# A change to a kernel

A Trainium2 kernel in raw Bass. Each change is traced through the code before it is run; then its result is given, and at the end why.

## The inputs

From the reference program:

~~~python
kernel_name = 'mk_decoder_preln_d1_seqx_r4_6d44ad'
~~~

The reference program's inputs, by name, type and shape:

~~~text
x: float32 [8, 512, 512]
ctx_1024: float32 [8, 64, 256]
mask_BxS2_bf1: bool [8, 64]
L0_attn_Wq: float32 [16, 512, 32]
L0_attn_bq: float32 [16, 32]
L0_attn_Wk: float32 [16, 512, 32]
L0_attn_bk: float32 [16, 32]
L0_attn_Wv: float32 [16, 512, 32]
L0_attn_bv: float32 [16, 32]
L0_attn_Wo: float32 [512, 512]
L0_attn_bo: float32 [512]
L0_xattn_Wq: float32 [512, 2048]
L0_xattn_Wk: float32 [256, 1024]
L0_xattn_Wv: float32 [256, 1024]
L0_xattn_Wo: float32 [2048, 512]
L0_ffn_A: float32 [8, 64, 512]
L0_ffn_Bw: float32 [8, 512, 64]
L0_ffn_Wg: float32 [8, 512]
~~~

## The kernel

This version passes the check below. Parts that the changes do not touch are left out, as marked.

~~~python
import concourse.bass as bass
from concourse import mybir
from concourse.alu_op_type import AluOpType as ALU
from contextlib import ExitStack
F32 = mybir.dt.float32
F32R = mybir.dt.float32r
F16 = mybir.dt.float16
BF16 = mybir.dt.bfloat16
U8 = mybir.dt.uint8
ACT = mybir.ActivationFunctionType
AX = mybir.AxisListType.X
P = 128
B, T, D = 8, 512, 512
TT = T // P
KT = D // P
H, HD = 16, D // 16
QUADS = H * HD // P
HQ = H // QUADS
XH, XG, XD = 16, 8, 128
S = 64
DC = 256
CT = DC // P
E, R = 8, 64
# ... lines 24 to 28 left out
def product(nc, out, lhs, rhs, start, stop):
    pairs = [(lhs[0], rhs[0]), (lhs[0], rhs[1]), (lhs[1], rhs[0])]
    for n, (a, b) in enumerate(pairs):
        last = nc.tensor.matmul(out, a, b, start=start and n == 0, stop=stop and n == 2)
    return last
def wait_all(engine, *waits):
# ... lines 35 to 41 stand in the diff
    COLS = KV + 2 * HH * D
    USES, BANKS = 2 + HH * KT + BP * HH, 6
    assert USES % BANKS == 0
    BS = B * S
    with ExitStack() as ctx:
        def sb(name, shape, dt):
            return ctx.enter_context(nc.sbuf_tensor("c_" + name, shape, dt))
        def sem(name):
            return ctx.enter_context(nc.semaphore("c_" + name))
        c_raw = sb("c_raw", [P, CT, BS], F32)
        c_hi, c_lo = (sb(f"c_{n}", [P, CT, BS], F32R) for n in ("hi", "lo"))
        w_raw = sb("w_raw", [P, 2, COLS], F32)
        w_hi, w_lo = (sb(f"w_{n}", [P, 2, COLS], F32R) for n in ("hi", "lo"))
        kv_hi, kv_lo = (sb(f"kv_{n}", [P, 2, 2, BS], F32R) for n in ("hi", "lo"))
        ws_raw = sb("ws_raw", [P, 2, 4 * D], F32)
        ws_hi, ws_lo = self_split
        stats = sb("stats", [P, TT, 6], F32)
        moments = sb("moments", [P, TT, 2], F32)
        var_eps, rstd, minus_half = (sb(n, [P, TT], F32) for n in ("var_eps", "rstd", "minus_half"))
        m_out = sb("m_out", [P, B, KT, HH, S], F32)
        bank = [ctx.enter_context(nc.psum_tensor(f"c_bank{n}", [P, 512], F32)) for n in range(BANKS)]
# ... lines 63 to 73 left out
        x_loaded, stats_ready, moments_ready, var_ready = sem("x_loaded"), sem("stats_ready"), sem("moments_ready"), sem("var_ready")
# ... lines 75 to 83 left out
        def _(sp):
            sp.dma_start(c_raw[:, :, :], ctx_t).then_inc(ctx_loaded, 16)
            sp.dma_start(w_raw[:, 0, 0:KV], w_group[0, :, 0:KV]).then_inc(kv0_loaded, 16)
            sp.dma_start(w_raw[:, 0, KV:], w_group[0, :, KV:]).then_inc(w_loaded[0], 16)
            def load_self(k):
                sp.dma_start(ws_raw[:, k % 2, :], w_self[:, k, :]).then_inc(ws_loaded[k % 2], 16)
# ... lines 90 to 96 stand in the diff
                wait_all(sp, (m_by_act, n * 4 + 4), (m_by_dve, n * 4 + 4))
                sp.dma_start(m_dram[:, :, bass.ds(n, 1), :].rearrange("b p g m -> p b (g m)"),
                             m_out[:, :, :, :, :].rearrange("p b t h s -> p b (t h s)")).then_inc(m_stored, 16)
                wait_all(sp, (vw_by_act, n * 4 + 4), (vw_by_dve, n * 4 + 4))
                rows = vw_dram[:, :, bass.ds(n, 1), :].rearrange("(bp b2) (h s) g e -> b2 h s bp (g e)", b2=2, h=HH)
                for b2 in range(2):
                    for h in range(HH):
                        sp.dma_start(rows[b2, h], vw_out[b2 * S:(b2 + 1) * S, :, h, :]).then_inc(vw_stored, 16)
            sp.sem_inc(m_stored, 16)
            sp.sem_inc(vw_stored, 64)
# ... lines 107 to 179 left out
        def _(dve):
# ... lines 181 to 192 left out
            def group(n, par, self_tile=None):
# ... lines 194 to 206 left out
                dve.wait_ge(vw_stored, n * 64 + 64)
                for u in range(3 + HH * KT, USES, 2):
                    bp, h = divmod(u - 2 - HH * KT, HH)
                    dve.wait_ge(bank_full, n * USES + u + 1)
                    nc.vector.tensor_copy(vw_out[:, bp, h, :], bank[u % BANKS][:, :]).then_inc(vw_by_dve, 1)
            with dve.Fori(0, XG // 2 - 1) as i:
                for par in range(2):
# ... lines 214 to 220 stand in the diff
            dve.wait_ge(moments_ready, TT)
            nc.vector.tensor_scalar(var_eps[:, :], moments[:, :, 1], EPS, None, ALU.add).then_inc(var_ready, 1)
# ... lines 223 to 229 stand in the diff
        def _(pe):
            pe.wait_ge(ctx_lo_ready, 1)
            def group(n, par, first):
                if first:
# ... lines 234 to 236 left out
                def drained(u):
                    before, m = (u - BANKS, n) if u >= BANKS else (u - BANKS + USES, n - 1)
                    if u < BANKS and first:
                        return
                    if before < 2:
                        pe.wait_ge(kv_lo_ready, m * 2 + before + 1)
                    elif before < 2 + HH * KT:
                        pe.wait_ge((m_by_act, m_by_dve)[before % 2], m * 4 + (before - 2) // 2 + 1)
                    else:
                        pe.wait_ge((vw_by_act, vw_by_dve)[before % 2], m * 4 + (before - 2 - HH * KT) // 2 + 1)
# ... lines 247 to 271 left out
def units_of_batch():
    out = []
    for q in range(QUADS):
        for i in range(TT):
            step = max(1, TT // (i + 1)) if i < 2 else 1
            step = min(step, HQ)
            for j in range(0, HQ, step):
# ... lines 279 to 308 stand in the diff
        def pb(name):
            return ctx.enter_context(nc.psum_tensor("a_" + name, [P, 512], F32))
        def sem(name):
            return ctx.enter_context(nc.semaphore("a_" + name))
        w_hi, w_lo = self_split
        bias = sb("bias", [P, 3, QUADS], F32)
        bias_q = sb("bias_q", [P, QUADS], F32)
        bo_all = sb("bo_all", [P, D], F32)
        ident_bf = sb("ident_bf", [P, P], BF16)
        causal = sb("causal", [P, P], F32)
        causal_bf = sb("causal_bf", [P, P], BF16)
        minus_half = sb("minus_half", [P, TT], F32)
        x_res = sb("x_res", [P, TT, D], F32)
        stats = sb("stats", [P, TT, 6], F32)
        moments = sb("moments", [P, TT, 2], F32)
        beat = sb("beat", [P, TT], F32)
        var_eps = sb("var_eps", [P, TT], F32)
        rstd = sb("rstd", [P, TT], F32)
        xt_hi, xt_lo = (sb(f"xt_{n}", [P, KT, T], F32R) for n in ("hi", "lo"))
        yt_hi, yt_lo = (sb(f"yt_{n}", [P, QUADS, T], F32R) for n in ("hi", "lo"))
        qk = [sb(f"qk{n}", [P, 4, T], F32R) for n in range(2)]
        Q_LO, Q_HI, K_HI, K_LO = range(4)
        stack = [sb(f"stack{n}", [3 * HD, 2, HQ, T], F32R) for n in range(2)]
        v_rest = sb("v_rest", [P, 2, D], F32)
        v = sb("v", [P, TT, H, 3, HD], BF16)
# ... lines 334 to 340 stand in the diff
        gemm = [pb(f"gemm{n}") for n in range(2)]
        score = [pb(f"score{n}") for n in range(2)]
        turned = [pb(f"turned{n}") for n in range(2)]
        out_y = [pb(f"out_y{n}") for n in range(2)]
        small_loaded, consts_pool, consts_ready = sem("small_loaded"), sem("consts_pool"), sem("consts_ready")
        x_loaded, x_res_loaded, x_res_ready = sem("x_loaded"), sem("x_res_loaded"), sem("x_res_ready")
        var_ready, rstd_ready, xn_ready = sem("var_ready"), sem("rstd_ready"), sem("xn_ready")
        gemm_full, gemm_drained = sem("gemm_full"), sem("gemm_drained")
# ... lines 349 to 351 left out
        v1_ready, v2_ready, v_ready = sem("v1_ready"), sem("v2_ready"), sem("v_ready")
        score_full, max_ready, probs_ready = sem("score_full"), sem("max_ready"), sem("probs_ready")
        turned_full, pt_hi_ready, pt_ready = sem("turned_full"), sem("pt_hi_ready"), sem("pt_ready")
        y_full, y_summed, y_ready = sem("y_full"), sem("y_summed"), sem("y_ready")
        yt_hi_ready = sem("yt_hi_ready")
        x1_stored = sem("x1_stored")
# ... lines 358 to 452 stand in the diff
            nc.gpsimd.memset(minus_half[:, :], -0.5).then_inc(consts_pool, 1)
            pool.wait_ge(consts_pool, 2)
            nc.gpsimd.affine_select(out=causal[:, :], in_=causal[:, :], compare_op=ALU.is_ge, fill=MASKED,
                                    base=0, pattern=[[-1, P]], channel_multiplier=1).then_inc(consts_pool, 1)
            pool.wait_ge(small_loaded, 32)
            def reciprocal_deviation(b):
                pool.wait_ge(var_ready, b)
                nc.gpsimd.tensor_tensor(rstd[:, :], var_eps[:, :], minus_half[:, :], ALU.pow).then_inc(rstd_ready, 1)
# ... lines 461 to 469 stand in the diff
                                            y_sum[:, g % 2, :].rearrange("p (h d) -> p h d", h=HQ),
                                            y_rec[:, g % 2, :].unsqueeze(2).to_broadcast([P, HQ, HD]),
                                            ALU.mult).then_inc(y_ready, 1)
# ... lines 473 to 554 stand in the diff
                nc.vector.bn_aggr(moments[:, t, :], stats[:, t, :]).then_inc(moments_ready, 1)
            def ln_variance(b):
                dve.wait_ge(moments_ready, 2 * TT * b)
# ... lines 558 to 573 stand in the diff
                    q, part = divmod(n, 2)
                    dve.wait_ge(qk_hi_ready, (b * QUADS + q) * 2 + part + 1)
                    ins = nc.vector.scalar_tensor_tensor(qk[q % 2][:, (Q_LO, K_LO)[part], :], bank[:, :],
                                                         bias_q[:, q:q + 1] if part == 0 else bias[:, 1, q:q + 1],
# ... lines 578 to 670 stand in the diff
                elif kind == "v":
                    half, pair = divmod(n, 2)
                    t, k4 = divmod(k, KT)
                    col, tok = WV + half * D // 2, (pair * 2 + t) * P
# ... lines 675 to 748 stand in the diff
    PAIRS = HS // P
    MW = XG * KT * 2 * S
    assert MW == XG * D and MW == KT * 2 * D
    def neighbour(b, t, d):
        bb, tt = b + (t + d) // TT, (t + d) % TT
        if isinstance(b, int) and not 0 <= bb < B:
            return None
        return bb, tt, bb * TT + tt
    with ExitStack() as ctx:
        def sb(name, shape, dt):
            return ctx.enter_context(nc.sbuf_tensor("b_" + name, shape, dt))
        def pb(name, shape=(P, 512)):
            return ctx.enter_context(nc.psum_tensor("b_" + name, list(shape), F32))
        def sem(name):
            return ctx.enter_context(nc.semaphore("b_" + name))
        vw_raw = sb("vw_raw", [P, MW], F32)
        m_hi, m_lo = ([sb(f"m{p}_{n}", [P, MW], F32R) for p in range(2)] for n in ("hi", "lo"))
        vw_hi, vw_lo = (sb(f"vw_{n}", [P, MW], F32R) for n in ("hi", "lo"))
        we_hi, we_lo = (sb(f"we_{n}", [P, KT, 2 * D], F32R) for n in ("hi", "lo"))
        wg_raw = sb("wg_raw", [P, KT, E], F32)
        wg = sb("wg", [P, KT, 2, E], F32R)
        ident = sb("ident", [P, P], F32)
# ... lines 771 to 781 left out
        xt2_hi, xt2_lo = (sb(f"xt2_{n}", [P, KT, P], F32R) for n in ("hi", "lo"))
        xt3_hi, xt3_lo = (sb(f"xt3_{n}", [P, KT, P], F32R) for n in ("hi", "lo"))
        row_max = sb("row_max", [P, XH], F32)
# ... lines 785 to 787 left out
        probs = sb("probs", [P, XH, S], F32)
        pt_hi, pt_lo = (sb(f"pt_{n}", [P, PAIRS, P], F32R) for n in ("hi", "lo"))
# ... lines 790 to 800 left out
        ht_hi, ht_lo = (sb(f"ht_{n}", [P, KT, P], F32R) for n in ("hi", "lo"))
        turn = [pb(f"turn{n}") for n in range(3)]
        score = pb("score", (P, 2, 512))
# ... lines 804 to 817 left out
        stats_ready = {k: sem(f"stats{k}_ready") for k in (2, 3)}
# ... lines 819 to 821 left out
        xn_ready = {k: sem(f"xn{k}_ready") for k in (2, 3)}
# ... lines 823 to 825 left out
        pt_full, pt_hi_ready, pt_ready = sem("pt_full"), sem("pt_hi_ready"), sem("pt_ready")
        score_full, masked, max_ready, shifted, exp_ready = sem("score_full"), sem("masked"), sem("max_ready"), sem("shifted"), sem("exp_ready")
        sum_ready, inv_ready, scale_ready, probs_ready = sem("sum_ready"), sem("inv_ready"), sem("scale_ready"), sem("probs_ready")
# ... lines 829 to 1252 left out
def build(nc, x, mask, w_group, ctx_t, w_self, bias_self, bo, w_experts, w_gate, out):
    m_dram = nc.dram_tensor("m_dram", [B, P, XG, KT * 2 * S], F32, kind="Internal").ap()
    vw_dram = nc.dram_tensor("vw_dram", [B, P, XG, D], F32, kind="Internal").ap()
    x1_dram = nc.dram_tensor("x1_dram", [B, T, D], F32, kind="Internal").ap()
    with ExitStack() as ctx:
        shared = ctx.enter_context(nc.sbuf_tensor("shared", [P, XG * D], F32))
# ... lines 1259 to 1269 stand in the diff
    import numpy as np
    import concourse.bacc as bacc
    from concourse.bass_utils import run_bass_kernel_spmd
    def rows(a):
        return a.reshape(-1, P, a.shape[-1]).transpose(1, 0, 2)
    heads = [np.asarray(w).transpose(1, 0, 2).reshape(D, H * HD) for w in (L0_attn_Wq, L0_attn_Wk, L0_attn_Wv)]
    w_self = rows(np.concatenate(heads + [np.asarray(L0_attn_Wo)], axis=1))
    bias_self = np.stack([np.asarray(v).reshape(QUADS, P).T for v in (L0_attn_bq, L0_attn_bk, L0_attn_bv)], axis=1)
# ... lines 1278 to 1280 left out
    w_group = np.concatenate([wk, wv, wq, wo], axis=2)
    ctx_t = rows(np.asarray(ctx_1024).reshape(B * S, DC).T)
# ... lines 1283 to 1295 left out
~~~

## The check

Each version is built for the chip and then run in the instruction-level simulator with its race detector on. The run must end, and the outputs must be finite and agree with the reference within bounds. A version can fail by a data race, a semaphore race, a deadlock, NaN or inf, wrong values, a read of memory that it has not written, or a refusal by the build. The simulator fills memory that was never written with NaN and refuses most reads of bytes that still belong to an earlier tile.

## Change 1, to the kernel above

~~~diff
--- before.py
+++ after.py
@@ -35,7 +35,7 @@
     values = [v if isinstance(v, int) else engine.snap(v) for _, v in waits]
     for (sem, _), v in zip(waits, values):
         engine.wait_ge(sem, v)
-def cross_products(nc, w_group, ctx_t, m_dram, vw_dram, w_self, self_split, x, x_in, xn, ident, vw_out, vw_stored):
+def cross_products(nc, w_group, ctx_t, m_dram, vw_dram, w_self, self_split, x, xn, ident, vw_out, vw_stored):
     HH = XH // XG
     BP = B // 2
     KV = 2 * CT * XD
@@ -90,7 +90,7 @@
             load_self(0)
             sp.dma_start(w_raw[:, 1, :], w_group[1]).then_inc(w_loaded[1], 16)
             load_self(1)
-            sp.dma_start(x_in[:, :, :], x[0].rearrange("(t p) c -> p t c", p=P)).then_inc(x_loaded, 16)
+            sp.dma_start(xn[:, :, :], x[0].rearrange("(t p) c -> p t c", p=P)).then_inc(x_loaded, 16)
             sp.wait_ge(ws_lo_ready, 2)
             load_self(2)
             def store(n, par):
@@ -214,7 +214,7 @@
                     group(i * 2 + par, par)
             dve.wait_ge(x_loaded, 16)
             for t in range(TT):
-                nc.vector.bn_stats(stats[:, t, :], x_in[:, t, :]).then_inc(stats_ready, 1)
+                nc.vector.bn_stats(stats[:, t, :], xn[:, t, :]).then_inc(stats_ready, 1)
             dve.wait_ge(stats_ready, TT)
             for t in range(TT):
                 nc.vector.bn_aggr(moments[:, t, :], stats[:, t, :]).then_inc(moments_ready, 1)
@@ -223,7 +223,7 @@
             group(XG - 2, 0, 1)
             dve.wait_ge(rstd_ready, 1)
             for t in range(TT):
-                nc.vector.tensor_scalar(xn[:, t, :], x_in[:, t, :], moments[:, t, 0:1], rstd[:, t:t + 1], ALU.subtract, ALU.mult)
+                nc.vector.tensor_scalar(xn[:, t, :], xn[:, t, :], moments[:, t, 0:1], rstd[:, t:t + 1], ALU.subtract, ALU.mult)
             group(XG - 1, 1, 2)
             split_self(3)
         @block.tensor
@@ -279,30 +279,49 @@
                 out.append((q, i, list(range(j, j + step))))
     return out
 STEPS = {"xt": 1, "yt": 1, "qk": KT, "v": 2 * KT, "o": KT}
-def beside_units(uses):
-    units = len(units_of_batch()) // 2
-    passes = {"xt": 8, "yt": 8, "qk": 3, "v": 1.5, "o": 3}
-    steps = [(kind, n, k) for kind, n in uses for k in range(STEPS[kind])]
-    out, done, total = [[] for _ in range(units)], 0, sum(passes[kind] for kind, _, _ in steps)
-    unit, completed = 0, -1
-    for kind, n, k in steps:
-        unit = max(unit, int(done / total * (units - 1)))
-        if k == STEPS[kind] - 1:
-            unit = max(unit, completed + 1)
-            completed = unit
-        out[unit].append((kind, n, k))
-        done += passes[kind]
-    assert not out[-1]
+LENGTH = {"xt": 2, "yt": 2, "qk": 3, "v": 1.5, "o": 3}
+def beside_pairs(uses, pairs, front):
+    out, filled = [[] for _ in range(pairs)], []
+    rest = sum(LENGTH[kind] * STEPS[kind] for _, kind, _ in uses[front:])
+    done, pair = 0, 0
+    for at, (b, kind, n) in enumerate(uses):
+        for k in range(STEPS[kind]):
+            if at < front:
+                pair = at
+            else:
+                pair = max(pair, front + int(done / rest * (pairs - front)), filled[at - 2] + 1 if at > 1 else 0)
+                done += LENGTH[kind]
+            out[pair].append(((b, kind, n), k))
+        filled.append(pair)
     return out
-def self_attention(nc, x, self_split, bias_self, bo, x1_dram, x_in, xn, ident, vw_stored, m_dram, m_raw):
+def self_attention(nc, x, self_split, bias_self, bo, x1_dram, xn, ident, vw_stored, m_dram, m_raw):
     UNITS = units_of_batch()
     NU = len(UNITS)
     PQ = NU // QUADS
-    HU = NU // 2
+    NP = NU // 2
     GROUPS = QUADS * TT
     V3 = 3 * HD
     WQ, WK, WV, WO = (n * D for n in range(4))
     ENDS = [q * TT + i if heads[-1] == HQ - 1 else None for q, i, heads in UNITS]
+    AHEAD = [(0, "xt", k) for k in range(KT)] + [(0, *u) for u in (("qk", 0), ("qk", 1), ("v", 0), ("v", 1), ("qk", 2))]
+    def early(b):
+        ends = [(b - 1, "yt", 3)] + [(b - 1, "o", t) for t in range(TT)]
+        return [(b, *u) for u in (("qk", 3), ("v", 2), ("v", 3), ("qk", 4), ("qk", 5))] + (ends if b else [])
+    def late(b):
+        more = b + 1 < B
+        uses = [(b, "qk", 6), (b, "qk", 7)] + [(b + 1, "xt", k) for k in range(KT)] * more
+        uses += [(b + 1, "qk", 0), (b + 1, "qk", 1)] * more + [(b, "yt", 0), (b, "yt", 1)]
+        return uses + [(b + 1, "v", 0), (b + 1, "v", 1), (b + 1, "qk", 2)] * more + [(b, "yt", 2)]
+    LAST = [(B - 1, "yt", 3)] + [(B - 1, "o", t) for t in range(TT)]
+    BESIDE = [steps for b in range(B) for steps in (*beside_pairs(early(b), NP // 2, 1), *beside_pairs(late(b), NP // 2, 2))]
+    USES = AHEAD + [use for b in range(B) for use in early(b) + late(b)] + LAST
+    NUMBER = {use: u for u, use in enumerate(USES)}
+    FILLED = [[use for use, k in steps if k == STEPS[use[1]] - 1] for steps in BESIDE]
+    def pairs_filling(use):
+        return [g for g, uses in enumerate(FILLED) if use in uses][0]
+    for b in range(B):
+        assert all(2 * (pairs_filling((b, "qk", n)) + 2) >= b * NU + (n // 2 - 1) * PQ for n in (5, 7))
+        assert all(pairs_filling((b, "v", n)) >= b * NP + 1 for n in (2, 3))
     with ExitStack() as ctx:
         def sb(name, shape, dt):
             return ctx.enter_context(nc.sbuf_tensor("a_" + name, shape, dt))
@@ -334,7 +353,7 @@
         neg_max = sb("neg_max", [P, GROUPS * HQ], F32)
         sums = sb("sums", [P, GROUPS * HQ], F32)
         probs = sb("probs", [P, 2, T], F32)
-        pt_hi, pt_lo = (sb(f"pt_{n}", [P, 2, T], F16) for n in ("hi", "lo"))
+        pt_hi, pt_lo = (sb(f"pt_{n}", [P, 4, T], F16) for n in ("hi", "lo"))
         y_sum = sb("y_sum", [P, 2, P], F32)
         y_rec = sb("y_rec", [P, 2, HQ], F32)
         y = sb("y", [P, TT, D], F32)
@@ -358,95 +377,61 @@
         stats_ready, moments_ready = sem("stats_ready"), sem("moments_ready")
         m_loaded = sem("m_loaded")
         block = ctx.enter_context(nc.Block())
-        LATE = ([("xt", k) for k in range(KT)] + [("yt", 0), ("yt", 1), ("qk", 0), ("qk", 1), ("v", 0), ("v", 1),
-                                                  ("yt", 2), ("qk", 2), ("qk", 3)])
-        EARLY = [("v", 2), ("v", 3), ("yt", 3), ("qk", 4), ("qk", 5)] + [("o", t) for t in range(TT)] + [("qk", 6), ("qk", 7)]
-        AHEAD = [("xt", k) for k in range(KT)] + [("qk", 0), ("qk", 1), ("v", 0), ("v", 1), ("qk", 2), ("qk", 3)]
-        late, early = beside_units(LATE), beside_units(EARLY)
-        def only(steps, wanted):
-            return [[step for step in unit if wanted(step[0])] for unit in steps]
-        BESIDE = {"first": only(early, lambda kind: kind not in ("yt", "o")), "late": late, "early": early,
-                  "last": only(late, lambda kind: kind == "yt")}
-        def completed(steps):
-            return [(kind, n) for unit in steps for kind, n, k in unit if k == STEPS[kind] - 1]
-        USES = {"first": AHEAD + completed(BESIDE["first"]), "loop": completed(late) + completed(early),
-                "last": completed(BESIDE["last"]) + [("yt", 3)] + [("o", t) for t in range(TT)]}
-        FIRST, G_ALL = len(USES["first"]), len(USES["loop"])
-        assert G_ALL % 2 == 0 and FIRST % 2 == 0
-        for steps in (late, early):
-            ends = [m for m, unit in enumerate(steps) for kind, n, k in unit if kind == "qk" and n % 2 and k == KT - 1]
-            assert all(m + 1 + 1 >= (j + 1) * PQ - 1 for j, m in enumerate(ends))
-        def use_of(it, kind, n):
-            table = "first" if it is None else "last" if isinstance(it, int) and it == B - 1 else "loop"
-            u = USES[table].index((kind, n))
-            return (u if it is None else it * G_ALL + FIRST + u), gemm[u % 2]
+        TAIL_BANK = {LAST[0]: turned[0], LAST[3]: score[0], LAST[4]: score[1]}
+        for t in range(2):
+            TAIL_BANK[LAST[1 + t]] = gemm[(NUMBER[B - 1, "yt", 2] + 1 + t) % 2]
+        def bank_of(use):
+            return TAIL_BANK[use] if use in TAIL_BANK else gemm[NUMBER[use] % 2]
         def drained(use):
-            return use + 3
+            return NUMBER[use] + 1
         def values(u, part):
             half, pair = divmod(u, 2)
             return v[:, pair * 2:pair * 2 + 2, half * H // 2:(half + 1) * H // 2, part, :]
         def rest(u):
             return v_rest[:, u % 2, :].rearrange("p (t h d) -> p t h d", t=2, d=HD)
-        def next_batch(it):
-            return 0 if it is None else it + 1
-        def unit_at(b, n):
-            d = -1 if n < 0 else n // NU
-            if isinstance(b, int) and not 0 <= b + d < B:
-                return None
-            return b + d, n - d * NU
-        def halves(engine, half):
-            half(0, 0, None, BESIDE["first"], True)
-            with engine.Fori(0, B - 2) as b:
-                half(b, HU, b, BESIDE["late"], True)
-                half(b + 1, 0, b, BESIDE["early"], True)
-            half(B - 2, HU, B - 2, BESIDE["late"], False)
-            half(B - 1, 0, B - 2, BESIDE["early"], False)
-            half(B - 1, HU, B - 1, BESIDE["last"], False)
+        def pair_units(g):
+            return (2 * g, 2 * g + 1) if 0 <= g < B * NP else ()
         STACK_DMAS = 16 * 3 * HQ
         @block.sync
         def _(sp):
             def load_x(b):
-                sp.dma_start(x_in[:, :, :], x[bass.ds(b, 1)].rearrange("b (t p) c -> p (b t) c", p=P)).then_inc(x_loaded, 16)
-            def stack_quad(b, q, it):
-                sp.wait_ge(gemm_drained, drained(use_of(it, "qk", 2 * q + 1)[0]))
+                sp.dma_start(xn[:, :, :], x[b].rearrange("(t p) c -> p t c", p=P)).then_inc(x_loaded, 16)
+            def stack_quad(b, q):
+                sp.wait_ge(gemm_drained, drained((b, "qk", 2 * q + 1)))
                 st = stack[q % 2]
                 for j in range(HQ):
                     rows = slice(j * HD, (j + 1) * HD)
                     for r, (of_q, of_k) in enumerate([(Q_HI, K_HI), (Q_HI, K_LO), (Q_LO, K_HI)]):
                         sp.dma_start(raw(st[r * HD:(r + 1) * HD, :, j, :]),
                                      raw(qk[q % 2][rows, of_q:of_k + 1:of_k - of_q, :])).then_inc(stacked[q % 2], 16)
-            def store_x1(it):
+            def store_x1(b):
                 for t in range(TT):
-                    sp.wait_ge(gemm_drained, drained(use_of(it, "o", t)[0]))
-                    sp.dma_start(x1_dram[bass.ds(it, 1), t * P:(t + 1) * P, :].rearrange("b p c -> p (b c)"),
-                                 x_res[:, t, :]).then_inc(x1_stored, 16)
-            def half(b, n0, it, beside, more):
-                if n0:
-                    if more:
-                        sp.wait_ge(xn_ready, (b + 1) * TT)
-                        load_x(b + 2)
-                    sp.wait_ge(x1_stored, b * TT * 16 + 16)
-                    sp.dma_start(x_res[:, :, :], x[bass.ds(b, 1)].rearrange("b (t p) c -> p (b t) c", p=P)).then_inc(x_res_loaded, 16)
-                    if not (isinstance(b, int) and b == B - 1):
-                        stack_quad(b + 1, 0, it)
-                        stack_quad(b + 1, 1, it)
-                else:
-                    stack_quad(b, 2, it)
-                    if it is not None:
-                        store_x1(it)
-                    stack_quad(b, 3, it)
+                    sp.wait_ge(gemm_drained, drained((b, "o", t)))
+                    sp.dma_start(x1_dram[b, t * P:(t + 1) * P, :], x_res[:, t, :]).then_inc(x1_stored, 16)
             sp.dma_start(bias[:, :, :], bias_self).then_inc(small_loaded, 16)
             sp.dma_start(bo_all[:, :], bo.to_broadcast([P, D])).then_inc(small_loaded, 16)
-            sp.sem_inc(x1_stored, 16)
+            sp.wait_ge(gemm_drained, drained((0, "xt", KT - 1)))
             load_x(1)
-            stack_quad(0, 0, None)
-            stack_quad(0, 1, None)
-            halves(sp, half)
+            stack_quad(0, 0)
+            for b in range(B):
+                stack_quad(b, 1)
+                stack_quad(b, 2)
+                if b:
+                    store_x1(b - 1)
+                stack_quad(b, 3)
+                if b:
+                    sp.wait_ge(x1_stored, b * TT * 16)
+                sp.dma_start(x_res[:, :, :], x[b].rearrange("(t p) c -> p t c", p=P)).then_inc(x_res_loaded, 16)
+                if b + 2 < B:
+                    sp.wait_ge(gemm_drained, drained((b + 1, "xt", KT - 1)))
+                    load_x(b + 2)
+                if b + 1 < B:
+                    stack_quad(b + 1, 0)
             sp.wait_ge(vw_stored, XG * 64 + 64)
             sp.dma_start(m_raw, m_dram[0].rearrange("p g m -> p (g m)")).then_inc(m_loaded, 16)
             store_x1(B - 1)
             sp.wait_ge(m_loaded, 16)
-            sp.wait_ge(x1_stored, B * TT * 16 + 16)
+            sp.wait_ge(x1_stored, B * TT * 16)
         @block.gpsimd
         def _(pool):
             nc.gpsimd.memset(causal[:, :], 0.0).then_inc(consts_pool, 1)
@@ -461,9 +446,10 @@
             def values_third(b, u):
                 pool.wait_ge(v2_ready, b * 4 + u + 1)
                 nc.gpsimd.tensor_tensor(values(u, 2), rest(u), values(u, 1), ALU.subtract).then_inc(v_ready, 1)
-            def half(b, n0, it, beside, more):
-                g0 = GROUPS // 2 if n0 else 0
-                for g in range(g0, g0 + GROUPS // 2):
+            values_third(0, 0)
+            values_third(0, 1)
+            for b in range(B):
+                for g in range(GROUPS):
                     q, i = divmod(g, TT)
                     pool.wait_ge(y_summed, b * GROUPS + g + 1)
                     nc.gpsimd.tensor_tensor(y[:, i, q * P:(q + 1) * P].rearrange("p (h d) -> p h d", h=HQ),
@@ -473,82 +459,78 @@
                     if g == 1:
                         values_third(b, 2)
                         values_third(b, 3)
-                    if g == 2 and more:
+                    if g == 2 and b + 1 < B:
                         reciprocal_deviation(b + 1)
                     if g == 2 * TT + 2:
                         pool.wait_ge(x_res_loaded, b * 16 + 16)
                         nc.gpsimd.tensor_tensor(x_res[:, :, :], x_res[:, :, :], bo_all[:, :].unsqueeze(1).to_broadcast([P, TT, D]),
                                                 ALU.add).then_inc(x_res_ready, 1)
-                    if g in (3 * TT + 1, 3 * TT + 2) and not (isinstance(b, int) and b == B - 1):
+                    if g in (3 * TT + 1, 3 * TT + 2) and b + 1 < B:
                         values_third(b + 1, g - 3 * TT - 1)
-            values_third(0, 0)
-            values_third(0, 1)
-            halves(pool, half)
         @block.scalar
         def _(act):
-            def high_part(it, kind, n):
-                use, bank = use_of(it, kind, n)
-                act.wait_ge(gemm_full, use + 1)
+            def high_part(use):
+                b, kind, n = use
+                bank = bank_of(use)
+                act.wait_ge(gemm_full, NUMBER[use] + 1)
                 if kind == "xt":
                     nc.scalar.activation(xt_hi[:, n, :], bank[:, :], ACT.Copy).then_inc(xt_hi_ready, 1)
                 elif kind == "yt":
                     nc.scalar.activation(yt_hi[:, n, :], bank[:, :], ACT.Identity, bias=bias[:, 2, n:n + 1]).then_inc(yt_hi_ready, 1)
                 elif kind == "qk":
                     q, part = divmod(n, 2)
-                    b = next_batch(it)
-                    if part == 0 and not (it is None and q < 2):
+                    if part == 0 and b * 2 + q // 2:
                         act.wait_ge(stacked[q % 2], (b * 2 + q // 2) * STACK_DMAS)
                     nc.scalar.activation(qk[q % 2][:, (Q_HI, K_HI)[part], :], bank[:, :], ACT.Identity,
                                          bias=bias_q[:, q:q + 1] if part == 0 else bias[:, 1, q:q + 1]).then_inc(qk_hi_ready, 1)
                 elif kind == "v":
                     nc.scalar.activation(values(n, 0), bank[:, :].rearrange("p (t h d) -> p t h d", t=2, d=HD),
                                          ACT.Copy).then_inc(v1_ready, 1)
-            def values_second(it, n):
-                act.wait_ge(gemm_drained, drained(use_of(it, "v", n)[0]))
-                nc.scalar.activation(values(n, 1), rest(n), ACT.Copy).then_inc(v2_ready, 1)
-            def exps(b, n):
-                q, i, heads = UNITS[n]
+            def values_second(use):
+                act.wait_ge(gemm_drained, drained(use))
+                nc.scalar.activation(values(use[2], 1), rest(use[2]), ACT.Copy).then_inc(v2_ready, 1)
+            def exps(s):
+                q, i, heads = UNITS[s % NU]
                 width = (i + 1) * P
-                act.wait_ge(max_ready, b * NU + n + 1)
+                act.wait_ge(max_ready, s + 1)
                 for k, j in enumerate(heads):
                     c = (q * TT + i) * HQ + j
-                    ins = nc.scalar.activation(probs[:, n % 2, k * width:(k + 1) * width],
-                                               score[n % 2][:, k * width:(k + 1) * width], ACT.Exp,
+                    ins = nc.scalar.activation(probs[:, s % 2, k * width:(k + 1) * width],
+                                               score[s % 2][:, k * width:(k + 1) * width], ACT.Exp,
                                                bias=neg_max[:, c:c + 1], accum_out=sums[:, c:c + 1])
                 ins.then_inc(probs_ready, 1)
-            def probs_hi(b, n):
-                q, i, heads = UNITS[n]
+            def probs_hi(s):
+                q, i, heads = UNITS[s % NU]
                 width = (i + 1) * P * len(heads)
-                act.wait_ge(turned_full, b * NU + n + 1)
-                nc.scalar.activation(pt_hi[:, n % 2, 0:width], turned[n % 2][:, 0:width], ACT.Copy).then_inc(pt_hi_ready, 1)
-            def half(b, n0, it, beside, more):
-                for m in range(HU):
-                    exps(b, n0 + m)
-                    if unit_at(b, n0 + m - 1):
-                        probs_hi(*unit_at(b, n0 + m - 1))
-                    for kind, n in completed(beside[max(0, m - 1):m]):
-                        high_part(it, kind, n)
-                    for kind, n in completed(beside[max(0, m - 2):max(0, m - 1)]):
-                        if kind == "v":
-                            values_second(it, n)
-            for kind, n in AHEAD:
-                if (kind, n) == ("qk", 0):
+                act.wait_ge(turned_full, s + 1)
+                nc.scalar.activation(pt_hi[:, s % 4, 0:width], turned[s % 2][:, 0:width], ACT.Copy).then_inc(pt_hi_ready, 1)
+            for use in AHEAD:
+                if use[1:] == ("qk", 0):
                     act.wait_ge(consts_ready, 3)
-                high_part(None, kind, n)
-                if kind == "v":
-                    values_second(None, n)
-            halves(act, half)
-            probs_hi(B - 1, NU - 1)
-            high_part(B - 1, "yt", 3)
+                high_part(use)
+                if use[1] == "v":
+                    values_second(use)
+            for s in pair_units(0):
+                exps(s)
+            for g in range(B * NP):
+                for s in pair_units(g):
+                    probs_hi(s)
+                for use in FILLED[g - 1] if g else []:
+                    if use[1] == "v":
+                        values_second(use)
+                for s in pair_units(g + 1):
+                    exps(s)
+                for use in FILLED[g]:
+                    high_part(use)
+            high_part(LAST[0])
         @block.vector
         def _(dve):
-            dve.sem_inc(gemm_drained, 2)
             nc.vector.tensor_copy(ident_bf[:, :], ident[:, :]).then_inc(consts_ready, 1)
             dve.wait_ge(consts_pool, 3)
             nc.vector.tensor_copy(causal_bf[:, :], causal[:, :]).then_inc(consts_ready, 1)
             def ln_stats(b, t):
                 dve.wait_ge(x_loaded, b * 16)
-                nc.vector.bn_stats(stats[:, t, :], x_in[:, t, :]).then_inc(stats_ready, 1)
+                nc.vector.bn_stats(stats[:, t, :], xn[:, t, :]).then_inc(stats_ready, 1)
             def ln_moments(b, t):
                 dve.wait_ge(stats_ready, (b - 1) * TT + t + 1)
                 nc.vector.memset(beat[:, t:t + 1], 0.0).then_inc(moments_ready, 1)
@@ -558,16 +540,16 @@
                 nc.vector.tensor_scalar(var_eps[:, :], moments[:, :, 1], EPS, None, ALU.add).then_inc(var_ready, 1)
             def ln_normalise(b, t):
                 dve.wait_ge(rstd_ready, b)
-                nc.vector.tensor_scalar(xn[:, t, :], x_in[:, t, :], moments[:, t, 0:1], rstd[:, t:t + 1],
+                nc.vector.tensor_scalar(xn[:, t, :], xn[:, t, :], moments[:, t, 0:1], rstd[:, t:t + 1],
                                         ALU.subtract, ALU.mult).then_inc(xn_ready, 1)
-            def low_part(it, kind, n):
-                use, bank = use_of(it, kind, n)
-                b = next_batch(it)
+            def low_part(use):
+                b, kind, n = use
+                bank = bank_of(use)
                 if kind == "xt":
                     dve.wait_ge(xt_hi_ready, b * KT + n + 1)
                     ins = nc.vector.tensor_tensor(xt_lo[:, n, :], bank[:, :], raw(xt_hi[:, n, :]), ALU.subtract)
                 elif kind == "yt":
-                    dve.wait_ge(yt_hi_ready, it * QUADS + n + 1)
+                    dve.wait_ge(yt_hi_ready, b * QUADS + n + 1)
                     ins = nc.vector.scalar_tensor_tensor(yt_lo[:, n, :], bank[:, :], bias[:, 2, n:n + 1], raw(yt_hi[:, n, :]),
                                                          ALU.add, ALU.subtract)
                 elif kind == "qk":
@@ -578,93 +560,91 @@
                                                          raw(qk[q % 2][:, (Q_HI, K_HI)[part], :]), ALU.add, ALU.subtract)
                 elif kind == "v":
                     dve.wait_ge(v1_ready, b * 4 + n + 1)
-                    if not (it is None and n < 2):
+                    if b * 4 + n > 1:
                         dve.wait_ge(v_ready, b * 4 + n - 1)
                     ins = nc.vector.tensor_tensor(rest(n), bank[:, :].rearrange("p (t h d) -> p t h d", t=2, d=HD),
                                                   values(n, 0), ALU.subtract)
                 else:
                     if n == 0:
-                        dve.wait_ge(x_res_ready, it + 1)
-                    dve.wait_ge(gemm_full, use + 1)
+                        dve.wait_ge(x_res_ready, b + 1)
+                    dve.wait_ge(gemm_full, NUMBER[use] + 1)
                     ins = nc.vector.tensor_tensor(x_res[:, n, :], bank[:, :], x_res[:, n, :], ALU.add)
                 ins.then_inc(gemm_drained, 1)
-            def row_max(b, n):
-                q, i, heads = UNITS[n]
+            def row_max(s):
+                q, i, heads = UNITS[s % NU]
                 width, k = (i + 1) * P, len(heads)
                 c = (q * TT + i) * HQ + heads[0]
-                dve.wait_ge(score_full, b * NU + n + 1)
-                nc.vector.tensor_reduce(neg_max[:, c:c + k], score[n % 2][:, 0:k * width].rearrange("p (h s) -> p h s", h=k),
+                dve.wait_ge(score_full, s + 1)
+                nc.vector.tensor_reduce(neg_max[:, c:c + k], score[s % 2][:, 0:k * width].rearrange("p (h s) -> p h s", h=k),
                                         AX, ALU.max, negate=True).then_inc(max_ready, 1)
-            def probs_lo(b, n):
-                q, i, heads = UNITS[n]
+            def probs_lo(s):
+                q, i, heads = UNITS[s % NU]
                 width = (i + 1) * P * len(heads)
-                dve.wait_ge(pt_hi_ready, b * NU + n + 1)
-                nc.vector.tensor_tensor(pt_lo[:, n % 2, 0:width], turned[n % 2][:, 0:width], pt_hi[:, n % 2, 0:width],
+                dve.wait_ge(pt_hi_ready, s + 1)
+                nc.vector.tensor_tensor(pt_lo[:, s % 4, 0:width], turned[s % 2][:, 0:width], pt_hi[:, s % 4, 0:width],
                                         ALU.subtract).then_inc(pt_ready, 1)
-            def outputs(b, n):
-                g = ENDS[n]
+            def outputs(s):
+                b, g = s // NU, ENDS[s % NU]
                 if g is None:
                     return
                 dve.wait_ge(y_full, b * GROUPS + g + 1)
-                if not (isinstance(b, int) and b == 0 and g < 2):
+                if b * GROUPS + g > 1:
                     dve.wait_ge(y_ready, b * GROUPS + g - 1)
                 nc.vector.reciprocal(y_rec[:, g % 2, :], sums[:, g * HQ:(g + 1) * HQ])
                 nc.vector.tensor_reduce(y_sum[:, g % 2, :].rearrange("p (h d) -> p h d", h=HQ),
                                         out_y[g % 2][:, 0:HQ * V3].rearrange("p (h k d) -> p h d k", h=HQ, k=3),
                                         AX, ALU.add).then_inc(y_summed, 1)
-            def half(b, n0, it, beside, more):
-                for m in range(HU):
-                    if unit_at(b, n0 + m - 1):
-                        probs_lo(*unit_at(b, n0 + m - 1))
-                    for kind, n in completed(beside[max(0, m - 1):m]):
-                        low_part(it, kind, n)
-                    if unit_at(b, n0 + m - 2):
-                        outputs(*unit_at(b, n0 + m - 2))
-                    if unit_at(b, n0 + m + 2):
-                        row_max(*unit_at(b, n0 + m + 2))
-                    if n0 == 0 and more:
-                        if TT <= m < 2 * TT:
-                            ln_stats(b + 1, m - TT)
-                        if TT < m <= 2 * TT:
-                            ln_moments(b + 1, m - 1 - TT)
-                        if m == 2 * TT + 1:
-                            ln_variance(b + 1)
-                        if m >= HU - TT:
-                            ln_normalise(b + 1, m - (HU - TT))
-            for kind, n in AHEAD:
-                if (kind, n) == ("qk", 0):
+            for use in AHEAD:
+                if use[1:] == ("qk", 0):
                     dve.wait_ge(small_loaded, 32)
                     nc.vector.tensor_scalar(bias_q[:, :], bias[:, 0, :], HD ** -0.5, None, ALU.mult).then_inc(consts_ready, 1)
                     dve.wait_ge(consts_ready, 3)
-                low_part(None, kind, n)
-            row_max(0, 0)
-            row_max(0, 1)
-            halves(dve, half)
-            probs_lo(B - 1, NU - 1)
-            for n in (NU - 2, NU - 1):
-                outputs(B - 1, n)
-            low_part(B - 1, "yt", 3)
-            for t in range(TT):
-                low_part(B - 1, "o", t)
+                low_part(use)
+            for s in pair_units(0):
+                row_max(s)
+            for g in range(B * NP):
+                b, at = divmod(g, NP)
+                for s in pair_units(g - 2):
+                    outputs(s)
+                for s in pair_units(g + 1):
+                    row_max(s)
+                for s in pair_units(g):
+                    probs_lo(s)
+                for use in FILLED[g]:
+                    low_part(use)
+                if b + 1 < B:
+                    if at < TT:
+                        ln_stats(b + 1, at)
+                    if 1 <= at <= TT:
+                        ln_moments(b + 1, at - 1)
+                    if at == TT + 1:
+                        ln_variance(b + 1)
+                    if NP // 2 - TT <= at < NP // 2:
+                        ln_normalise(b + 1, at - (NP // 2 - TT))
+            for g in (B * NP - 2, B * NP - 1):
+                for s in pair_units(g):
+                    outputs(s)
+            for use in LAST:
+                low_part(use)
         @block.tensor
         def _(pe):
-            def step_of_product(it, kind, n, k):
-                use, out = use_of(it, kind, n)
+            def step_of_product(use, k):
+                b, kind, n = use
+                u, out = NUMBER[use], bank_of(use)
                 if k == 0:
-                    if kind == "xt" and it is not None:
-                        pe.wait_ge(xn_ready, (it + 1) * TT)
+                    if kind == "xt" and b:
+                        pe.wait_ge(xn_ready, b * TT)
                     if kind == "yt":
-                        pe.wait_ge(y_ready, it * GROUPS + (n + 1) * TT)
-                    if (kind, n) == ("o", 0):
-                        pe.wait_ge(gemm_drained, drained(use_of(it, "yt", QUADS - 1)[0]))
-                    pe.wait_ge(gemm_drained, drained(use - 2))
+                        pe.wait_ge(y_ready, b * GROUPS + (n + 1) * TT)
+                    if u > 1 and use not in TAIL_BANK:
+                        pe.wait_ge(gemm_drained, drained(USES[u - 2]))
                 if kind in ("xt", "yt"):
                     for t in range(TT):
                         last = nc.tensor.transpose(out[:, t * P:(t + 1) * P], (xn if kind == "xt" else y)[:, t, n * P:(n + 1) * P],
                                                    ident[:, :])
                 elif kind == "qk":
                     if n == 0:
-                        pe.wait_ge(gemm_drained, drained(use_of(it, "xt", k)[0]))
+                        pe.wait_ge(gemm_drained, drained((b, "xt", k)))
                     col = (WQ, WK)[n % 2] + n // 2 * P
                     last = product(nc, out[:, :], [w[:, k, col:col + P] for w in (w_hi, w_lo)],
                                    [xt[:, k, :] for xt in (xt_hi, xt_lo)], k == 0, k == KT - 1)
@@ -675,74 +655,93 @@
                     last = product(nc, out[:, t * D // 2:(t + 1) * D // 2], [xt[:, k4, tok:tok + P] for xt in (xt_hi, xt_lo)],
                                    [w[:, k4, col:col + D // 2] for w in (w_hi, w_lo)], k4 == 0, k4 == KT - 1)
                 else:
+                    if n == 0 or use in LAST:
+                        pe.wait_ge(gemm_drained, drained((b, "yt", k)))
                     last = product(nc, out[:, :], [yt[:, k, n * P:(n + 1) * P] for yt in (yt_hi, yt_lo)],
                                    [w[:, k, WO:WO + D] for w in (w_hi, w_lo)], k == 0, k == KT - 1)
                 if k == STEPS[kind] - 1:
                     last.then_inc(gemm_full, 1)
-            def whole_product(it, kind, n):
-                for k in range(STEPS[kind]):
-                    step_of_product(it, kind, n, k)
-            def scores(b, n):
+            def whole_product(use):
+                for k in range(STEPS[use[1]]):
+                    step_of_product(use, k)
+            def scores(s):
+                b, n = divmod(s, NU)
                 q, i, heads = UNITS[n]
                 if n % PQ == 0:
                     pe.wait_ge(stacked[q % 2], (b * 2 + q // 2 + 1) * STACK_DMAS)
+                if s > 1:
+                    pe.wait_ge(probs_ready, s - 1)
                 width = (i + 1) * P
                 st = stack[q % 2]
                 for k, j in enumerate(heads):
                     at = k * width
-                    nc.tensor.matmul(score[n % 2][:, at:at + width], st[:, 0, j, i * P:(i + 1) * P], st[:, 1, j, 0:width],
+                    nc.tensor.matmul(score[s % 2][:, at:at + width], st[:, 0, j, i * P:(i + 1) * P], st[:, 1, j, 0:width],
                                      start=k == 0, stop=False)
-                for k, j in enumerate(heads):
+            def mask(s):
+                q, i, heads = UNITS[s % NU]
+                width = (i + 1) * P
+                for k in range(len(heads)):
                     at = k * width
-                    last = nc.tensor.matmul(score[n % 2][:, at + i * P:at + width], ident_bf[:, :], causal_bf[:, :],
+                    last = nc.tensor.matmul(score[s % 2][:, at + i * P:at + width], ident_bf[:, :], causal_bf[:, :],
                                             start=False, stop=k == len(heads) - 1)
                 last.then_inc(score_full, 1)
-            def turn(b, n):
-                q, i, heads = UNITS[n]
-                pe.wait_ge(probs_ready, b * NU + n + 1)
+            def turn(s):
+                q, i, heads = UNITS[s % NU]
+                pe.wait_ge(probs_ready, s + 1)
+                if s > 1:
+                    pe.wait_ge(pt_ready, s - 1)
                 for c in range((i + 1) * len(heads)):
-                    last = nc.tensor.transpose(turned[n % 2][:, c * P:(c + 1) * P], probs[:, n % 2, c * P:(c + 1) * P],
+                    last = nc.tensor.transpose(turned[s % 2][:, c * P:(c + 1) * P], probs[:, s % 2, c * P:(c + 1) * P],
                                                ident[:, :])
                 last.then_inc(turned_full, 1)
-            def weigh(b, n):
+            def weigh(s):
+                b, n = divmod(s, NU)
                 q, i, heads = UNITS[n]
                 g = q * TT + i
-                pe.wait_ge(pt_ready, b * NU + n + 1)
+                pe.wait_ge(pt_ready, s + 1)
                 if heads[0] == 0:
-                    if not (isinstance(b, int) and b == 0 and g < 2):
+                    if b * GROUPS + g > 1:
                         pe.wait_ge(y_summed, b * GROUPS + g - 1)
                     if q % 2 == 0 and i % 2 == 0:
                         pe.wait_ge(v_ready, b * 4 + q + i // 2 + 1)
                 for k, j in enumerate(heads):
                     at = j * V3
-                    for s in range(i + 1):
-                        c = (k * (i + 1) + s) * P
-                        val = v[:, s, q * HQ + j, :, :].rearrange("p k d -> p (k d)")
-                        nc.tensor.matmul(out_y[g % 2][:, at:at + V3], pt_hi[:, n % 2, c:c + P], val,
-                                         start=s == 0, stop=False)
-                        last = nc.tensor.matmul(out_y[g % 2][:, at:at + 2 * HD], pt_lo[:, n % 2, c:c + P], val[:, 0:2 * HD],
-                                                start=False, stop=s == i)
+                    for t in range(i + 1):
+                        c = (k * (i + 1) + t) * P
+                        val = v[:, t, q * HQ + j, :, :].rearrange("p k d -> p (k d)")
+                        nc.tensor.matmul(out_y[g % 2][:, at:at + V3], pt_hi[:, s % 4, c:c + P], val,
+                                         start=t == 0, stop=False)
+                        last = nc.tensor.matmul(out_y[g % 2][:, at:at + 2 * HD], pt_lo[:, s % 4, c:c + P], val[:, 0:2 * HD],
+                                                start=False, stop=t == i)
                 if ENDS[n] is not None:
                     last.then_inc(y_full, 1)
-            def half(b, n0, it, beside, more):
-                for m in range(HU):
-                    turn(b, n0 + m)
-                    for step in beside[m]:
-                        step_of_product(it, *step)
-                    if unit_at(b, n0 + m + 2):
-                        scores(*unit_at(b, n0 + m + 2))
-                    if unit_at(b, n0 + m - 1):
-                        weigh(*unit_at(b, n0 + m - 1))
             for use in AHEAD:
-                whole_product(None, *use)
+                whole_product(use)
             pe.wait_ge(consts_ready, 3)
-            scores(0, 0)
-            scores(0, 1)
-            halves(pe, half)
-            weigh(B - 1, NU - 1)
-            whole_product(B - 1, "yt", 3)
-            for t in range(TT):
-                whole_product(B - 1, "o", t)
+            for s in pair_units(0):
+                scores(s)
+            for s in pair_units(0):
+                mask(s)
+            for g in range(B * NP):
+                for s in pair_units(g):
+                    turn(s)
+                for s in pair_units(g + 1):
+                    scores(s)
+                for s in pair_units(g + 1):
+                    mask(s)
+                for step in BESIDE[g]:
+                    step_of_product(*step)
+                for s in pair_units(g - 1):
+                    weigh(s)
+            for s in pair_units(B * NP - 1):
+                weigh(s)
+            pe.wait_ge(gemm_drained, drained((B - 1, "yt", 2)))
+            for use in LAST[1:]:
+                for k in range(KT - 1):
+                    step_of_product(use, k)
+            whole_product(LAST[0])
+            for use in LAST[1:]:
+                step_of_product(use, KT - 1)
 def cross_attention_and_experts(nc, x1_dram, m_raw, m_dram, vw_dram, mask, w_experts, w_gate, out):
     HS = XH * S
     HALF = XG // 2
@@ -1259,11 +1258,11 @@
         vw_stored = ctx.enter_context(nc.semaphore("vw_stored"))
         with ExitStack() as inner:
             self_split = [inner.enter_context(nc.sbuf_tensor(f"w_self_{n}", [P, KT, 4 * D], F32R)) for n in ("hi", "lo")]
-            x_in, xn = (inner.enter_context(nc.sbuf_tensor(n, [P, TT, D], F32)) for n in ("x_in", "xn"))
+            xn = inner.enter_context(nc.sbuf_tensor("xn", [P, TT, D], F32))
             ident = inner.enter_context(nc.sbuf_tensor("ident", [P, P], F32))
             vw_out = shared[:, :].rearrange("p (b h e) -> p b h e", b=B // 2, h=XH // XG)
-            cross_products(nc, w_group, ctx_t, m_dram, vw_dram, w_self, self_split, x, x_in, xn, ident, vw_out, vw_stored)
-            self_attention(nc, x, self_split, bias_self, bo, x1_dram, x_in, xn, ident, vw_stored, m_dram, shared[:, :])
+            cross_products(nc, w_group, ctx_t, m_dram, vw_dram, w_self, self_split, x, xn, ident, vw_out, vw_stored)
+            self_attention(nc, x, self_split, bias_self, bo, x1_dram, xn, ident, vw_stored, m_dram, shared[:, :])
         cross_attention_and_experts(nc, x1_dram, shared, m_dram, vw_dram, mask, w_experts, w_gate, out)
 def kernel(x, ctx_1024, mask_BxS2_bf1, L0_attn_Wq, L0_attn_bq, L0_attn_Wk, L0_attn_bk, L0_attn_Wv, L0_attn_bv, L0_attn_Wo,
            L0_attn_bo, L0_xattn_Wq, L0_xattn_Wk, L0_xattn_Wv, L0_xattn_Wo, L0_ffn_A, L0_ffn_Bw, L0_ffn_Wg):
~~~

### Trace

1. Hunks in order.
 - `cross_products` loses `x_in`. The batch 0 load, `bn_stats` and the normalise all use `xn`, the last in place.
 - `beside_units` becomes `beside_pairs`. `AHEAD`, `early`, `late`, `BESIDE`, `USES` and the asserts are redefined; `LAST` and `FILLED` are new.
 - `pt_hi`/`pt_lo` go from 2 to 4 slots.
 - The `halves` loops and `Fori` become static loops over pairs. `drained` becomes `NUMBER[use] + 1` and `dve.sem_inc(gemm_drained, 2)` goes.
 - SP gets a new order of `stack_quad`, `store_x1`, `load_x` and the `x_res` load. The `x1_stored` offset of 16 goes.
 - Pool's loop is unrolled by batch. ACT and DVE work by pairs.
 - PE splits `scores` from `mask`, adds waits on `probs_ready` and `pt_ready`, and puts the tail's products in `turned[0]`, `score[0..1]` and `gemm`.
 - `build` allocates only `xn`.

2. Sizes. H=16, HD=32, QUADS=4, HQ=4, TT=4. Units per quad are 1 (i=0, step 4), 2 (i=1, step 2), 4 and 4, so 11. NU=44, PQ=11, NP=22. Quad starts are units 0, 11, 22, 33. STACK_DMAS = 16*3*4 = 192. Space: `x_in` frees 8 KiB per partition. The two `pt` tensors grow by 2*512*2 = 2 KiB each, so space shrinks overall.

3. In-place normalise of `xn`. Does it read and write the same elements at the same position? `tensor_scalar(xn[:, t, :], xn[:, t, :], ...)` overlaps fully, not shifted, so each port rewrites only what it has read. The reload `load_x(b + 2)` waits for `drained((b + 1, "xt", KT - 1))`, the last transpose reading `xn`. The first `load_x(1)` waits in the same way. Closed.

4. Buffer reuse by pairs. PE iteration g runs turn(g), scores(g+1), mask(g+1), BESIDE[g], weigh(g-1).
 - `pt_hi` slot s%4 was last read by weigh of pair g-2, issued in iteration g-1 before turn(g). `probs_hi` waits for `turned_full`. PE matmuls complete in order, as the Trainium skill's TensorE page states. Ordered.
 - `turned[s % 2]` is guarded by `pt_ready, s - 1`, and `score[s % 2]` by `probs_ready, s - 1`.
 - `probs[s % 2]` is rewritten only after `max_ready`, hence after scores issued behind turn(g-1).

5. Where do the late uses fall? rest = 8+24+4+24+12+2 = 74, front 2, 9 pairs to spread over. Locally: qk6 at 0, qk7 at 1, xt0 and xt1 at 2, xt2 and xt3 at 3, qk0 at 4, qk1 ends at 5, yt0 at 5, yt1 at 6, v0 ends at 7, v1 at 9, qk2 and yt2 at 10. Is `stack[0]` free for the next batch's quad 0? qk1 fills in pair 16 of the batch. Scores are then issued for units below 36, and quad 2 ends at 32. Safe, although no assert names it.

6. Early uses for b>0. rest = 48+2+48 = 98. v2 ends at 2, v3 at 3, qk4 at 4, qk5 at 5 (done=45, 4.59, so 1+4), yt3 at 5, o3 at 10. Scores of quad 2 start with unit 22, local pair 11, in PE iteration 10. qk5 is filled in iteration 5, so `stack_quad(b, 2)` can run before it.

7. Early uses for b=0, where `(ends if b else [])` is empty. The list is qk3, v2, v3, qk4, qk5, with pairs=11 and front=1. rest = 8*1.5 + 8*1.5 + 4*3 + 4*3 = 48.
 - qk3: pair 0.
 - v2: done 0 to 10.5, last step 1+int(2.19)=3.
 - v3: last step done=22.5, 1+int(4.69)=5.
 - qk4: last step done=33, 1+int(6.875)=7.
 - qk5: steps at done 36, 39, 42, 45 give 7.5, 8.125, 8.75, 9.375, so pairs 8, 9, 9, 10.

 The last step of (0,"qk",5), the one that increments `gemm_full`, is in BESIDE[10].

8. Does anything in PE iteration 10 need qk5 before BESIDE[10]? `for s in pair_units(g + 1): scores(s)` with g=10 takes units 22 and 23. For s=22, b=0, n=22 and q=2. `n % PQ == 0` holds, so PE executes `pe.wait_ge(stacked[0], (0 + 1 + 1) * 192)`, which is 384.
 - Who raises `stacked[0]`? `stack_quad(0, 0)` gives 192. The next 192 come from `stack_quad(0, 2)`.
 - That one starts with `sp.wait_ge(gemm_drained, drained((0, "qk", 5)))`. NUMBER is 9 (AHEAD) + 4 = 13, so the wait is for 14.
 - `gemm_drained` reaches 14 only by DVE's `low_part` of qk5. It waits for `qk_hi_ready`, from ACT's `high_part`, which waits `gemm_full, 14`.
 - `gemm_full` 14 comes from `if k == STEPS[kind] - 1` in BESIDE[10], behind the blocked `scores(22)` in PE's own stream.

 The cycle is PE → SP → DVE → ACT → PE.

9. Can another increment break it? The removed `dve.sem_inc(gemm_drained, 2)` has no successor, and `stacked[0]` is touched only by `stack_quad`. `stack_quad(0, 2)` is SP's third stacking, with nothing passing it. The values are constants, so the cycle holds on every schedule.

10. Do the new asserts refuse this in the build? For n=5, b=0: 2*(10+2)=24 >= 11, a lower bound only. For n=7: pair 11+1=12, 2*14=28 >= 22. v2 at 3 and v3 at 5 are >= 1. All pass, and no upper bound is asserted. `out[pair]` has index 10 of 11, in range.

11. Does anything fail before PE iteration 10? Quad 1 begins at unit 11, pair 5, scored in iteration 4. qk3 fills in iteration 0, so it is satisfied. Pool's `values_third(0, 3)` needs v3 (pair 5), whose second part is made in ACT iteration 6. DVE's `outputs` of group 4 comes in iteration 7 and needs `y_ready` 3, which can arrive. `reciprocal_deviation(1)` needs `ln_variance` at iteration 5, reachable. The early gemm banks wait for use u-2, always filled in `AHEAD` or in an earlier pair.

12. Tail, briefly. The `LAST` products use banks whose readers have finished (`probs_ready`, `pt_ready` and the drained yt2), and `gemm_full` rises in the order yt3, o0 to o3. No fault there, and it is never reached.

13. Weighing. The reuse orders hold. The one fault is certain: in batch 0 the spread without ends puts the end of qk5 in pair 10, while scores of unit 22 are issued in that iteration ahead of it. The forecast is that PE, SP, ACT and DVE stop in batch 0, with `stacked[0]` at 192 against 384.

Verdict before the run: it deadlocks (chance of passing: 4 in 100).

### Result

The version deadlocked.

~~~text
DeadlockException: Deadlock detected!
simulate(): machine quiescent with 40 timeline(s) still parked — deadlock:
  core 0 I-1023: parked on SemWait { wait: SyncWait { sync_type: semaphore, id: 139, ant_name: Some("a_gemm_drained"), wait_mode: sem_ge_imm, wait_value: Some(14), wait_reg: None }, receive_overhead_ns: 0 }
  core 0 I-1541: parked on SemWait { wait: SyncWait { sync_type: semaphore, id: 154, ant_name: Some("a_y_summed"), wait_mode: sem_ge_imm, wait_value: Some(8), wait_reg: None }, receive_overhead_ns: 35 }
  core 0 I-2003: parked on SemWait { wait: SyncWait { sync_type: semaphore, id: 148, ant_name: Some("a_max_ready"), wait_mode: sem_ge_imm, wait_value: Some(23), wait_reg: None }, receive_overhead_ns: 8 }
[cut]
~~~

## Trying a fix

Step 8 found this fault. `a_gemm_drained` parked at 14 is SP's wait for `(0, "qk", 5)`, and `a_max_ready` parked at 23 is ACT waiting for unit 22, whose `scores` stand before `BESIDE[10]`. The printed message is cut before any PE line. Batch 0's early uses must fill sooner.

~~~diff
--- before.py
+++ after.py
@@ -314,5 +314,8 @@
         return uses + [(b + 1, "v", 0), (b + 1, "v", 1), (b + 1, "qk", 2)] * more + [(b, "yt", 2)]
     LAST = [(B - 1, "yt", 3)] + [(B - 1, "o", t) for t in range(TT)]
-    BESIDE = [steps for b in range(B) for steps in (*beside_pairs(early(b), NP // 2, 1), *beside_pairs(late(b), NP // 2, 2))]
+    SHORT = 2
+    BESIDE = [steps for b in range(B) for steps in (*beside_pairs(early(b), NP // 2 - (0 if b else SHORT), 1),
+                                                    *([] if b else [[] for _ in range(SHORT)]),
+                                                    *beside_pairs(late(b), NP // 2, 2))]
     USES = AHEAD + [use for b in range(B) for use in early(b) + late(b)] + LAST
     NUMBER = {use: u for u, use in enumerate(USES)}
@@ -323,4 +326,5 @@
         assert all(2 * (pairs_filling((b, "qk", n)) + 2) >= b * NU + (n // 2 - 1) * PQ for n in (5, 7))
         assert all(pairs_filling((b, "v", n)) >= b * NP + 1 for n in (2, 3))
+        assert all(pairs_filling((b, "qk", n)) + 1 < (b * NU + n // 2 * PQ) // 2 for n in (3, 5, 7))
     with ExitStack() as ctx:
         def sb(name, shape, dt):
~~~

With nine pairs, batch 0 fills qk3 at 0, v2 at 2, v3 at 4, qk4 at 6 and qk5 at 8, two iterations before `scores(22)`. Two empty pairs keep the index. The old bound holds (20 against 11), and the new assert holds for quads 1 to 3 in every batch. No memory or semaphore count changes. The risk is a hidden race or stall in later batches or the tail, which never ran; a recount of their waits found none. Chance of passing: 80 in 100.

The patched version passed the check.

The pass confirms that qk5 of batch 0 now fills before `scores(22)`, and that the later batches and the tail run; no chip ran the patched version. The patch cures the fault by moving products, with no added wait. It gives up beside work in pairs 9 and 10 of batch 0. The new assert omits quad 0: `(b + 1, "qk", 1)` still lacks an upper bound, and would be the next place to mend.

## Why change 1 failed

Each engine's waits run in program order, so a product must be issued ahead of any wait in the same stream that needs it. Here `scores` stands before `BESIDE[g]` in each iteration, so the product must finish in an earlier slot; this comes from the code. Before change 1, `only(early, ...)` filtered the list after it had been spread, so leaving uses out moved nothing. The cycle's values are constants, so a chip would hang as well (not run).

The trace in hindsight. The forecast was right. Steps 7 and 8 decided it, and both hold: the spread over 48 and the wait for 384 ahead of `BESIDE[10]`. A recount confirms 9 + 4 + 1 = 14, step 6's pairs 2, 3, 4, 5, 5, 10, step 5's sum 74, and step 10's 24 against 11 and 28 against 22. In the failing run ACT stops at `exps(22)`, ahead of the `gemm_full` wait that step 8 places in the cycle; both hang on PE's blocked scores. That run left steps 3, 4 and 12 untested beyond batch 0's first half. The patched version ran every batch and the tail and met no fault there.

To carry over. When work is spread over slots in proportion to a list's total, recompute the placement for every batch whose list differs, as the first and last do here, and compare each product's finishing slot with the slot whose earlier-issued wait needs it. An assert that gives only a lower bound does not cover this.
